# A change to a kernel

A Trainium2 kernel in Tile for eight cores. Each change is traced through the code before it is run; then its result is given, and at the end why.

## The inputs

From the reference program:

~~~python
kernel_name = 'mk_adj_preln_d1_adj_r2_580e47'
_drawn_inputs = setup_float32
def setup_float32(seed: int=0):
    np.random.seed(seed)
    _w = jnp.asarray
    def _rec_inputs():
        import jax
        import jax.numpy as jnp
        _gk = jax.random.key(0)
        x = -9.806e-05 + 1 * jax.random.normal(jax.random.fold_in(_gk, 1), (2048, 128), jnp.float32)
        _a = jax.random.bernoulli(jax.random.fold_in(_gk, 2), 0.0078125, (2048, 2048))
        _a = jnp.logical_or(_a, jnp.eye(2048, dtype=bool))
        _af = _a.astype(jnp.float32)
        _af = _af * jax.random.uniform(jax.random.fold_in(_gk, 3), (2048, 2048), jnp.float32, 0.05, 1)
        adj = _af
        return (x, adj)
    x, adj = _rec_inputs()
    def _L0_gnn_setup():
        import jax, jax.numpy as jnp
        import numpy as np
        N_NODE = 2048
        N_FEA_IN = 128
        N_FEA_OUT = 128
        key = jax.random.key(0)
        k_x, k_a, k_w, k_att = jax.random.split(key, 4)
        stdv_w = 1.0 / np.sqrt(N_FEA_OUT)
        stdv_a = 1.0 / np.sqrt(2 * N_FEA_OUT)
        X = jax.random.normal(k_x, (N_NODE, N_FEA_IN), dtype=jnp.float32)
        A = jax.random.uniform(k_a, (N_NODE, N_NODE), dtype=jnp.float32)
        W = jax.random.uniform(k_w, (N_FEA_IN, N_FEA_OUT), minval=-stdv_w, maxval=stdv_w, dtype=jnp.float32)
        a = jax.random.uniform(k_att, (1, 2 * N_FEA_OUT), minval=-stdv_a, maxval=stdv_a, dtype=jnp.float32)
        return {'X': X, 'A': A, 'W': W, 'a': a}
    _L0_gnn_all = _L0_gnn_setup()
    _L0_gnn_in = {k: v for k, v in _L0_gnn_all.items() if k in ('W', 'a')}
    del _L0_gnn_all
    return {'x': x, 'adj': adj, 'L0_gnn_W': _L0_gnn_in['W'], 'L0_gnn_a': _L0_gnn_in['a']}
def setup_float32(seed=0):
    import zlib
    import numpy as np
    out = dict(_drawn_inputs(seed))
    spreads = {}
    factors = {}
    for name, (base, spread) in spreads.items():
        noise = np.random.default_rng([zlib.crc32(name.encode()), seed]).standard_normal(out[name].shape)
        drawn = base * np.exp(spread * noise) if base else spread * noise
        out[name] = jnp.asarray(drawn.astype(out[name].dtype))
    for name, factor in factors.items():
        out[name] = (out[name] * factor).astype(out[name].dtype)
    return out
def setup_inputs():
    return {k: jnp.asarray(v).astype(jnp.bfloat16) for k, v in setup_float32(0).items()}
~~~

## The kernel

This version passes the check below.

~~~python
import concourse.bass as bass
from concourse import mybir
from concourse.libnrt import PhysicalAddress, get_dma_mask_from_physical, logical_to_physical_core_id
from concourse.masks import make_identity
A = mybir.AluOpType
AF = mybir.ActivationFunctionType
BF = mybir.dt.bfloat16
F32 = mybir.dt.float32
GROUPS = [list(range(8))]
CORES = ("core_a", "core_b", "hbm")
def input_shard_spec():
    return {"x": (CORES, None), "adj": (CORES, None)}
def kernel(tc, ins, outs):
    nc = tc.nc
    x, adj, W, a = ins["x"], ins["adj"], ins["L0_gnn_W"], ins["L0_gnn_a"]
    out = outs[0]
    NT = 16
    with (
        tc.sbuf_pool(name="sb", bufs=1) as p,
        tc.sbuf_pool(name="wk", bufs=3) as wk,
        tc.tile_pool(name="ps", bufs=1, space=bass.MemoryType.PSUM) as pp,
        tc.manual_schedule(),
    ):
        nc.scalar.preload_act_table_set("natural_log_exp_and_others")
        xs = p.tile([128, 2, 128], BF, name="xs")
        nc.sync.dma_start(out=xs[:].rearrange("p k f -> p (k f)"), in_=x.rearrange("(p k) f -> p (k f)", k=2))
        wt = p.tile([128, 128], BF, name="wt")
        nc.sync.dma_start(out=wt[:], in_=W[:, :])
        ar = p.tile([1, 256], BF, name="ar")
        nc.gpsimd.dma_start(out=ar[:], in_=a[:, :])
        adjv = adj.rearrange("(p k) i -> p k i", k=2)
        an = []
        for c in range(4):
            anc = p.tile([128, 2, 512], BF, name="an%d" % c)
            halves = [anc[:, k, :] for k in range(2)]
            if c == 0:
                halves = [p.tile([128, 512], BF, name="an0_%d" % k)[:] for k in range(2)]
                for k in range(2):
                    nc.sync.dma_start(out=halves[k], in_=adjv[:, k, 0:512])
            elif c < 3:
                nc.sync.dma_start(out=anc[:], in_=adjv[:, :, c * 512 : (c + 1) * 512])
            an.append([h.rearrange("p (r q m) -> p r q m", q=128, m=2) for h in halves])
        warm = p.tile([128, 128], BF, name="warm")
        nc.vector.memset(warm[:], 0.0)
        def pieces(r):
            if r == 3:
                return [slice(0, 256)]
            if r < 4:
                return [slice(0, 128), slice(128, 256)]
            return [slice(c, c + 64) for c in (0, 128, 64, 192)]
        slots = [range(0, 1), range(1, 3), range(3, 6), range(6, 8)]
        O = [p.tile([128, len(rs), 256], BF, name="O%d" % i) for i, rs in enumerate(slots)]
        for o in O:
            nc.vector.memset(o[:], 0.0)
        ident = p.tile([128, 128], BF, name="ident")
        make_identity(nc, ident[:])
        epst = p.tile([128, 1], F32, name="epst")
        nc.gpsimd.memset(epst[:], 1e-5)
        one1 = p.tile([1, 1], BF, name="one1")
        nc.gpsimd.memset(one1[:], 1.0)
        sall = p.tile([128, NT, 2], F32, name="sall")
        XW = p.tile([128, NT, 128], BF, name="XW")
        B0 = p.tile([128, 8, 128], BF, name="B0")
        B1 = [p.tile([128, 8, 64], BF, name="B1_%d" % h) for h in range(2)]
        with tc.collective(
            replica_groups=GROUPS, shared_outs=[sall[:], XW[:], B0[:], B1[0][:], B1[1][:], *(o[:] for o in O)], sems=8
        ) as cc:
            def bcast(k, dst, src):
                inc = cc.remote_dma_broadcast_einops(dst, src, remote_sem=cc.sems[k], repeat="R p f -> S p R f")
                cc.wait_inc(cc.sems[k], inc, acquire=[dst])
            psd = pp.tile([128, 128], F32, name="psd", tag="b")
            def spin(n, psd):
                for _ in range(n):
                    nc.tensor.matmul(psd[:], warm[:], warm[:], start=True, stop=True)
            AT = p.tile([128, NT, 256], BF, name="AT")
            psAs = {}
            def tpose(c, qs, ks=(0, 1)):
                if c not in psAs:
                    psAs[c] = pp.tile([128, 4, 256], BF, name="psA", tag=["t3", "m1", "b1", "m0"][c])
                for q in qs:
                    for k in ks:
                        nc.tensor.transpose(
                            psAs[c][:, q, k * 128 : (k + 1) * 128], an[c][k][:, q // 2, :, q % 2], ident[:]
                        )
            def tevac(c, copy):
                copy(out=AT[:, c * 4 : c * 4 + 4, :], in_=psAs[c][:])
            st = p.tile([128, 2, 6], F32, name="st")
            mv = p.tile([128, 2, 2], F32, name="mv")
            hb = [p.tile([128, 128], BF, name="hb%d" % t) for t in range(2)]
            hT = [p.tile([128, 128], BF, name="hT%d" % t) for t in range(2)]
            wT = p.tile([128, 128], BF, name="wT")
            acol = p.tile([128, 2], BF, name="acol")
            wa = p.tile([128, 2], BF, name="wa")
            rstd = p.tile([128, 2], F32, name="rstd")
            lnv = p.tile([128, 2], F32, name="lnv")
            so = p.tile([128, 2, 2], F32, name="so")
            for t in range(2):
                nc.vector.bn_stats(out=st[:, t, :], in_=xs[:, t, :])
            for t in range(2):
                nc.vector.bn_aggr(out=mv[:, t, :], in_=st[:, t, :])
            for t in range(2):
                nc.vector.tensor_scalar(
                    out=hb[t][:], in0=xs[:, t, :], scalar1=mv[:, t, 0:1], scalar2=0.0, op0=A.subtract, op1=A.max
                )
            spin(20, psd)
            psw = pp.tile([128, 128], BF, name="psw", tag="m0")
            nc.tensor.transpose(psw[:], wt[:], ident[:])
            nc.scalar.copy(out=wT[:], in_=psw[:])
            pst = [pp.tile([128, 128], BF, name="pst%d" % t, tag=["t0", "t2"][t]) for t in range(2)]
            psa = pp.tile([128, 4], F32, name="psa", tag="m1")
            for h in range(2):
                nc.tensor.matmul(psa[:, h : h + 1], ar[0:1, h * 128 : (h + 1) * 128], one1[:], start=True, stop=True)
            nc.scalar.copy(out=acol[:], in_=psa[:, 0:2])
            nc.scalar.activation(out=lnv[:], in_=mv[:, :, 1], func=AF.Ln, bias=epst[:])
            nc.scalar.activation(out=rstd[:], in_=lnv[:], func=AF.Exp, scale=-0.5)
            spin(2, psd)
            for t in range(2):
                nc.tensor.transpose(pst[t][:], hb[t][:], ident[:])
                nc.vector.tensor_copy(out=hT[t][:], in_=pst[t][:])
            psa2 = pp.tile([128, 4], F32, name="psa2", tag="b1")
            nc.tensor.matmul(psa2[:, 0:2], wT[:], acol[:], start=True, stop=True)
            nc.scalar.copy(out=wa[:], in_=psa2[:, 0:2])
            tpose(0, range(4), [0])
            psS = pp.tile([128, 2, 2], F32, name="psS", tag="t1")
            for t in range(2):
                nc.tensor.matmul(psS[:, t, :], hT[t][:], wa[:], start=True, stop=True)
            nc.vector.tensor_tensor(
                out=so[:], in0=psS[:], in1=rstd[:].unsqueeze(2).to_broadcast([128, 2, 2]), op=A.mult
            )
            bcast(0, sall[:].rearrange("p (r k) h -> p r (k h)", k=2), so[:].rearrange("p k h -> p (k h)"))
            nc.vector.memset(anc[0:1, 0, 0:1], 0.0)
            nc.sync.dma_start(out=anc[:], in_=adjv[:, :, 1536:])
            Po = p.tile([128, 2], BF, name="Po")
            nc.scalar.activation(out=Po[:], in_=so[:, :, 1], func=AF.Exp, scale=0.99)
            E2o = p.tile([128, 2], F32, name="E2o")
            nc.scalar.activation(out=E2o[:], in_=so[:, :, 1], func=AF.Exp, scale=0.01)
            tpose(0, range(4), [1])
            tevac(0, nc.vector.tensor_copy)
            psx = pp.tile([128, 2, 128], F32, name="psx", tag="t2")
            for t in range(2):
                nc.tensor.matmul(psx[:, t, :], hT[t][:], wt[:], start=True, stop=True)
            xwo = p.tile([128, 2, 128], BF, name="xwo")
            nc.vector.tensor_tensor(
                out=xwo[:], in0=psx[:], in1=rstd[:].unsqueeze(2).to_broadcast([128, 2, 128]), op=A.mult
            )
            tpose(1, range(4))
            tevac(1, nc.vector.tensor_copy)
            tpose(2, [0])
            Qb = p.tile([128, NT], BF, name="Qb")
            Qc = p.tile([128, NT], F32, name="Qc")
            Pe = p.tile([128, NT], F32, name="Pe")
            E2 = p.tile([128, NT], F32, name="E2")
            nc.scalar.activation(out=Qb[:], in_=sall[:, :, 0], func=AF.Exp, scale=0.99)
            nc.scalar.activation(out=Pe[:], in_=sall[:, :, 1], func=AF.Exp)
            nc.scalar.activation(out=E2[:], in_=sall[:, :, 1], func=AF.Exp, scale=0.01)
            nc.scalar.activation(out=Qc[:], in_=sall[:, :, 0], func=AF.Exp, scale=0.99)
            Qbc = p.tile([128, 2048], BF, name="Qbc")
            for c in range(4):
                psq = pp.tile([128, 512], F32, name="psq", tag=["t0", "t1", "t2", "b"][c])
                for q in range(4):
                    t = c * 4 + q
                    nc.tensor.matmul(
                        psq[:, q * 128 : (q + 1) * 128], Qb[:, t : t + 1].to_broadcast([128, 128]), ident[:],
                        start=True, stop=True,
                    )
                w = 256 if c == 0 else 512
                for o in range(0, 512, w):
                    nc.scalar.copy(out=Qbc[:, c * 512 + o : c * 512 + o + w], in_=psq[:, o : o + w])
            tpose(2, [1, 2, 3])
            Pbc = p.tile([128, 256], BF, name="Pbc")
            def pbc():
                psp = pp.tile([128, 256], F32, name="psp", tag="m1")
                for k in range(2):
                    nc.tensor.matmul(
                        psp[:, k * 128 : (k + 1) * 128], Po[:, k : k + 1].to_broadcast([128, 128]), ident[:],
                        start=True, stop=True,
                    )
                nc.scalar.copy(out=Pbc[:], in_=psp[:])
            G = p.tile([128, NT, 2048], BF, name="G")
            GT = p.tile([128, 2, NT, 128], BF, name="GT")
            order = [(0, 0, 2), (1, 0, 2), (0, 2, 4), (1, 2, 4), (0, 4, 8), (1, 4, 8), (2, 0, 8)]
            order += [(0, 8, 16), (1, 8, 16), (2, 8, 16)] + [(u, 0, 16) for u in range(3, NT)]
            for u, lo, hi in order:
                nc.vector.tensor_scalar(
                    out=G[:, u, lo * 128 : hi * 128], in0=Qbc[:, lo * 128 : hi * 128], scalar1=Pe[:, u : u + 1],
                    scalar2=E2[:, u : u + 1], op0=A.mult, op1=A.max,
                )
            psH = {}
            def mains(k, tiles, bank, lo=0, hi=128):
                w = hi - lo
                psm = pp.tile([128, 512], F32, name="psm", tag=bank)
                for u in range(NT):
                    for j, t in enumerate(tiles):
                        nc.tensor.matmul(
                            psm[:, j * w : (j + 1) * w], G[:, u, t * 128 : (t + 1) * 128],
                            AT[:, u, k * 128 + lo : k * 128 + hi],
                            start=u == 0 and j == 0, stop=u == NT - 1, skip_group_check=True,
                        )
                return psm
            class Unit:
                def __init__(self, psm, n, gt, att=None):
                    self.psm, self.n, self.gt = psm[:, :n], n, gt
                    tiles = [wk.tile([128, 512], F32, name=nm) for nm in ("ab", "rc", "sg")]
                    self.ab, self.rc, self.sg = (t[:, :n] for t in tiles)
                    self.att = wk.tile([128, 512], BF, name="att", bufs=4)[:, :n] if att is None else att
                def abs(self):
                    nc.scalar.activation(out=self.ab, in_=self.psm, func=AF.Abs)
                def ln(self):
                    nc.scalar.activation(out=self.rc, in_=self.ab, func=AF.Ln)
                def exp(self):
                    nc.scalar.activation(out=self.rc, in_=self.rc, func=AF.Exp, scale=-2.0)
                def mul(self):
                    nc.vector.tensor_tensor(out=self.sg, in0=self.psm, in1=self.gt, op=A.mult)
                def out(self):
                    nc.vector.scalar_tensor_tensor(
                        out=self.att, in0=self.rc, scalar=3e38, in1=self.sg, op0=A.min, op1=A.mult
                    )
            def gts(k, tiles):
                return GT[:, k, tiles[0] : tiles[-1] + 1, :].rearrange("p a b -> p (a b)")
            def evac(k, tiles, psm):
                un = Unit(psm, len(tiles) * 128, gts(k, tiles))
                for step in (un.abs, un.ln, un.exp, un.mul, un.out):
                    step()
                return un.att
            def bmm(tiles, att, psB):
                for j, t in enumerate(tiles):
                    nc.tensor.matmul(
                        psB[:], att[:, j * 128 : (j + 1) * 128], XW[:, t, :], start=t == 0, stop=t == NT - 1,
                    )
            def hmm(kk, Bh, h, part):
                for k, r in part:
                    if (k, h) not in psH:
                        psH[k, h] = pp.tile([128, 64], F32, name="psH", tag=["t2", "t3", "b", "t1"][2 * k + h])
                    nc.tensor.matmul(
                        psH[k, h][:], AT[:, 2 * r + kk, k * 128 : (k + 1) * 128], Bh(r),
                        start=kk == 0 and r == 0, stop=kk == 1 and r == 7, skip_group_check=True,
                    )
            def hmm0(part):
                for kr in part:
                    for h in range(2):
                        hmm(0, lambda r: B0[:, r, h * 64 : (h + 1) * 64], h, [kr])
            krs = [(k, r) for k in range(2) for r in range(8)]
            def bout(k, psB, lo, hi, sem, Ball):
                Bs = p.tile([128, hi - lo], BF, name="Bs%d" % sem)
                nc.vector.tensor_scalar(
                    out=Bs[:], in0=psB[:, lo:hi], scalar1=E2o[:, k : k + 1], scalar2=None, op0=A.mult
                )
                bcast(sem, Ball[:], Bs[:])
            g0 = [list(range(c * 4, c * 4 + 4)) for c in range(4)]
            g1 = g0[:3] + [[12, 13], [14], [15]]
            ps0 = [pp.tile([128, 512], F32, name="ps0_%d" % c, tag="t%d" % c) for c in range(4)]
            for n, (u, lo, hi) in enumerate(order):
                for t in range(lo, hi):
                    nc.tensor.matmul(
                        ps0[t // 4][:, (t % 4) * 128 : (t % 4 + 1) * 128], G[:, u, t * 128 : (t + 1) * 128],
                        AT[:, u, 0:128], start=u == 0 and t % 4 == 0, stop=u == NT - 1, skip_group_check=True,
                    )
                if n == 1:
                    pbc()
                    tevac(2, nc.scalar.copy)
                if 2 <= n < 6:
                    tpose(3, [n - 2])
                if n == 5:
                    tevac(3, nc.scalar.copy)
            bcast(1, XW[:].rearrange("p (r k) f -> p r (k f)", k=2), xwo[:].rearrange("p k f -> p (k f)"))
            for k in range(2):
                for t in range(NT):
                    nc.gpsimd.tensor_scalar(
                        out=GT[:, k, t, :], in0=Pbc[:, k * 128 : (k + 1) * 128], scalar1=Qc[:, t : t + 1],
                        scalar2=1.0, op0=A.mult, op1=A.max,
                    )
            psB0 = pp.tile([128, 128], F32, name="psB0", tag="b1")
            at0 = [evac(0, g0[c], ps0[c]) for c in range(4)]
            m = [mains(1, g1[0], "m0")]
            bmm(g0[0], at0[0], psB0)
            bmm(g0[1], at0[1], psB0)
            m.append(mains(1, g1[1], "m1"))
            bmm(g0[2], at0[2], psB0)
            bmm(g0[3], at0[3], psB0)
            bout(0, psB0, 0, 128, 2, B0)
            psB1 = pp.tile([128, 128], F32, name="psB1", tag="b1")
            at1 = [evac(1, g1[0], m[0])]
            m.append(mains(1, g1[2], "t0"))
            bmm(g1[0], at1[0], psB1)
            at1.append(evac(1, g1[1], m[1]))
            m.append(mains(1, g1[3], "t1"))
            at1.append(evac(1, g1[2], m[2]))
            bmm(g1[1], at1[1], psB1)
            m.append(mains(1, g1[4], "m0"))
            at1.append(evac(1, g1[3], m[3]))
            ma = mains(1, [15], "m1", 0, 64)
            mb = mains(1, [15], "t0", 64, 128)
            att15 = wk.tile([128, 512], BF, name="att", bufs=4)
            un = Unit(m[4], 128, gts(1, [14]))
            ua = Unit(ma, 64, GT[:, 1, 15, 0:64], att15[:, 0:64])
            ub = Unit(mb, 64, GT[:, 1, 15, 64:128], att15[:, 64:128])
            for step in (
                un.abs, un.ln, ua.abs, un.exp, ua.ln, ub.abs, ua.exp, ub.ln, ub.exp,
                un.mul, ua.mul, un.out, ub.mul, ua.out, ub.out,
            ):
                step()
            bmm(g1[2], at1[2], psB1)
            bmm(g1[3], at1[3], psB1)
            hmm0(krs[:4])
            bmm(g1[4], un.att, psB1)
            hmm0(krs[4:13])
            bmm(g1[5], att15, psB1)
            hmm0(krs[13:])
            for h in range(2):
                bout(1, psB1, h * 64, h * 64 + 64, 3 + h, B1[h])
            spin(20, pp.tile([128, 128], F32, name="psd2", tag="m0"))
            own = O[0][:, 0, :].rearrange("p (k f) -> p k f", k=2)
            for h in range(2):
                hmm(1, lambda r: B1[h][:, r, :], h, krs)
                for k in range(2):
                    fs = slice(h * 64, h * 64 + 64)
                    nc.vector.tensor_tensor(out=own[:, k, fs], in0=psH[k, h][:], in1=xs[:, k, fs], op=A.add)
            for arm in tc.SwitchCoreId([mybir.EngineType.Pool]):
                rank = arm.logical % 8
                base = arm.logical - rank
                phys = [logical_to_physical_core_id(base + r, arm.node_id_4) for r in range(8)]
                masks = [get_dma_mask_from_physical(phys[r], phys[0]) for r in range(8)]
                if rank:
                    dst = PhysicalAddress.from_phys(phys[0])
                    g = next(i for i, rs in enumerate(slots) if rank in rs)
                    for cols in pieces(rank):
                        cc.remote_dma(
                            O[g][:, rank - slots[g][0], cols], O[0][:, 0, cols], remote_sem=cc.sems[4 + g],
                            pid=dst.pnc, routing_id=dst.rid, dma_engine_mask=masks[rank],
                        )
                else:
                    for g, rs in list(enumerate(slots))[1:]:
                        inc = sum(bin(masks[r]).count("1") * len(pieces(r)) for r in rs)
                        cc.wait_inc(cc.sems[4 + g], inc, acquire=[O[g][:]])
            outv = out.rearrange("(r p k) f -> p r (k f)", p=128, k=2)
            for g, rs in enumerate(slots):
                nc.sync.dma_start(out=outv[:, rs[0] : rs[-1] + 1, :], in_=O[g][:])
~~~

## The check

Each version is built for the chip and then run in the instruction-level simulator with its race detector on. The run must end, and the outputs must be finite and agree with the reference within bounds. A version can fail by a data race, a semaphore race, a deadlock, NaN or inf, wrong values, a read of memory that it has not written, or a refusal by the build. The simulator fills memory that was never written with NaN and refuses most reads of bytes that still belong to an earlier tile. Tile gives a tile its slot at its first write; tiles of one tag take their slots in the order in which the code first writes them, while other ready work may be reordered; a deadlock over slots is found when the kernel is built.

## Change 1, to the kernel above

~~~diff
--- before.py
+++ after.py
@@ -163,9 +163,7 @@
                         psq[:, q * 128 : (q + 1) * 128], Qb[:, t : t + 1].to_broadcast([128, 128]), ident[:],
                         start=True, stop=True,
                     )
-                w = 256 if c == 0 else 512
-                for o in range(0, 512, w):
-                    nc.scalar.copy(out=Qbc[:, c * 512 + o : c * 512 + o + w], in_=psq[:, o : o + w])
+                nc.scalar.copy(out=Qbc[:, c * 512 : (c + 1) * 512], in_=psq[:])
             tpose(2, [1, 2, 3])
             Pbc = p.tile([128, 256], BF, name="Pbc")
             def pbc():
@@ -178,8 +176,8 @@
                 nc.scalar.copy(out=Pbc[:], in_=psp[:])
             G = p.tile([128, NT, 2048], BF, name="G")
             GT = p.tile([128, 2, NT, 128], BF, name="GT")
-            order = [(0, 0, 2), (1, 0, 2), (0, 2, 4), (1, 2, 4), (0, 4, 8), (1, 4, 8), (2, 0, 8)]
-            order += [(0, 8, 16), (1, 8, 16), (2, 8, 16)] + [(u, 0, 16) for u in range(3, NT)]
+            order = [(0, 0, 4), (1, 0, 4), (2, 0, 8), (3, 0, 8), (0, 4, 16), (1, 4, 16), (2, 8, 16), (3, 8, 16)]
+            order += [(u, 0, 16) for u in range(4, NT)]
             for u, lo, hi in order:
                 nc.vector.tensor_scalar(
                     out=G[:, u, lo * 128 : hi * 128], in0=Qbc[:, lo * 128 : hi * 128], scalar1=Pe[:, u : u + 1],
@@ -255,12 +253,12 @@
                         ps0[t // 4][:, (t % 4) * 128 : (t % 4 + 1) * 128], G[:, u, t * 128 : (t + 1) * 128],
                         AT[:, u, 0:128], start=u == 0 and t % 4 == 0, stop=u == NT - 1, skip_group_check=True,
                     )
-                if n == 1:
+                if n == 0:
                     pbc()
                     tevac(2, nc.scalar.copy)
-                if 2 <= n < 6:
-                    tpose(3, [n - 2])
-                if n == 5:
+                if n in (1, 3):
+                    tpose(3, [n - 1, n])
+                if n == 3:
                     tevac(3, nc.scalar.copy)
             bcast(1, XW[:].rearrange("p (r k) f -> p r (k f)", k=2), xwo[:].rearrange("p k f -> p (k f)"))
             for k in range(2):
~~~

### Trace

1. The hunks in order.
   - Hunk 1: the evacuation of `psq` for c=0 becomes one 512-column ScalarE copy instead of two of 256. It touches `Qbc` and tags t0, t1, t2, b.
   - Hunk 2: `order` is rewritten. It drives the VectorE writes of `G` and the first pass of matmuls into `ps0` (tags t0..t3).
   - Hunk 3: the trip numbers n at which `pbc()`, `tevac(2)`, `tpose(3, ...)` and `tevac(3)` are issued. It touches m1, b1, m0, `Pbc` and `AT`.
   - No semaphore, pool tag or tile shape changes.

2. Hunk 1. For c=0 the old code copied 0:256 and 256:512. The new line copies `Qbc[:, c * 512 : (c + 1) * 512]` from `psq[:]`, which is [128, 512] F32, one full 2 KiB bank. For c=1..3 the old w was 512, so those copies are unchanged. All 2048 columns of `Qbc` are still written before `G` reads them. ScalarE reads PSUM and writes BF16 to SBUF, which is legal. Nothing is lost here.

3. Hunk 2, coverage of `G`.
   - u=0 has (0,4) and (4,16), and u=1 the same.
   - u=2 has (0,8) and (8,16), and u=3 the same.
   - u=4..15 have (0,16).
   
   Every (u, t) pair occurs exactly once. The VectorE loop and the matmul loop use the same list, so each matmul reads a `G` slice written by the matching tensor_scalar. Column 16*128 = 2048 is the end, so no index goes out of bounds. Coverage of `G` closes.

4. Hunk 2, accumulation. The matmul flag is `start=u == 0 and t % 4 == 0`. The bank is `ps0[t // 4]`, so t=0..3 go to t0, t=4..7 to t1, t=8..11 to t2 and t=12..15 to t3. Correctness needs the u=0, t%4==0 matmul to be the first one in each bank. The question is whether the new order still gives that.
   - n=0, (0,0,4): t=0 has start=True on t0, and t=1..3 find clear bits and overwrite. Bank t0 is correct.
   - n=1, (1,0,4): adds into t0.
   - n=2, (2,0,8): t=0..3 add into t0. Then t=4..7 write t1 with u=2, so start=False. No u=0 matmul has touched t1 under `ps0_1` yet.
   - n=3, (3,0,8): the same, and t=4..7 again write t1 with start=False.
   - n=4, (0,4,16): u=0, t=4 has start=True on t1.

5. What n=4 does to t1. A matmul with start set clears the written bits over the whole 2 KiB bank in the quadrants it writes and overwrites its own columns, as the Trainium skill's PSUM page states. So t=4 overwrites columns 0:128. Then t=5, 6, 7 (start=False, bits now clear) overwrite columns 128:512 with the u=0 product. The sums left there by u=2 and u=3 are gone from all four tiles. Step 3 shows that u=2 and u=3 occur for t=4..7 only at n=2 and n=3, so they are never added again.

6. Is the old order free of this? There (0,4,8) and (1,4,8) precede (2,0,8), so u=0 opens t1 first. The defect therefore comes from moving (2,0,8) and (3,0,8) ahead of (0,4,16). For t2 and t3 the new order is sound: (0,4,16) sets start at t=8 and t=12 before (1,4,16) and (2,8,16) arrive.

7. State of t1 at n=2. The last tile on that tag is `psq` for c=1. Its four matmuls each have start=True, so each clears the bits of the bank and sets its own 128 columns. After q=3 only columns 384:512 have bits set. At n=2 the writes for t=4, 5, 6 overwrite, while t=7 adds to the old broadcast values of `psq`. Those values are finite, and step 5 wipes the result before `evac` reads it. Could the simulator refuse this add as a read of an earlier tile's bytes? The bits are set there, so an accumulate does consume old data; whether the refusal rule covers a matmul's own accumulate is not settled by the printed lines. `skip_group_check=True` also turns off the group check, so that check is not the likely place to stop.

8. Size of the loss. Each `ps0_1` value sums over 2048 nodes, and 256 of them are missing. The adjacency has density 1/128 plus the diagonal, so about 17 terms per row, of which about 2 are dropped. `un.out` computes `rc * sg`, which is GT divided by the sum, so tiles 4..7 of `at0` rise by very roughly 15 percent, unevenly by row. On the core whose own nodes are in tiles 2 and 3, the diagonal term of its k=0 nodes (tile 2) is lost as well.

9. Path to the output. `bmm(g0[1], at0[1], psB0)` adds a quarter of `psB0` from those tiles. `B0` is broadcast and `hmm(0, ...)` uses it for half of the nodes. The attention path is not small beside `xs`: it sums 2048 weighted `XW` rows and then about 17 `B` rows. The systematic error is a couple of percent of a large term, with more on individual rows. About 15 remaining terms per row make an all-zero sum very unlikely. The result stays finite.

10. Hunk 3.
    - n=0 issues `pbc()` and `tevac(2, nc.scalar.copy)`. `tpose(2, [1, 2, 3])` stands earlier, so `psAs[2]` is complete. `pbc` takes m1 after `psA` of c=1, whose `tevac(1, ...)` is already written.
    - n=1 gives `tpose(3, [0, 1])` and n=3 gives `tpose(3, [2, 3])`, so all four q are covered.
    - `tevac(3)` follows at n=3 after those transposes. `AT[:, 12:16]` is first needed at u=12, far later. `AT[:, 8:12]` is written at n=0 and read from u=8.
    - m0 held `psw`, already copied to `wT`.
    
    No slot cycle arises: every earlier holder has its reader written before the new first write.

11. Ordering between engines. The `G` writes, the `ps0` matmuls and the copies are tracked tile accesses with the same kinds of producer and consumer as before. The two writes of t1 in steps 4 and 5 are both TensorE, whose matmuls complete in program order, so the overwrite is deterministic and is not a race.

12. Weighing. The certain fault is the late start on bank t1: u=2 and u=3 vanish from tiles 4..7 on every schedule. The possible earlier stop is the accumulate of t=7 onto `psq` leftovers, if the simulator treats it as a stale read. The rest closes. The forecast is finite but wrong output, with a small chance that the bound absorbs an error of a few percent.

Verdict before the run: it gives wrong values (chance of passing: 6 in 100).

### Result

The version read memory that it had not written, or went out of bounds.

~~~text
concourse.bass_interp.WorkerFailure: Worker process crashed during simulation: 1 (exit code 1), 2 (exit code 1), 3 (exit code 1), 4 (exit code 1), 5 (exit code 1), 6 (exit code 1), 7 (exit code 1), 8 (exit code 1)
Worker 1 raised RuntimeError: Attempt to read data for psum tensor ps0_1_312 (id: 17) accessed memory that's potentially conflicting with
- psq_264 (line 159, id: 13)
(The other workers' errors are in this exception's `raised`, and on stderr.)
~~~

## Trying a fix

Steps 4 and 5 found the late start, and step 7 the possible refusal: `ps0_1_312` (id 17) inherits tag t1 from `psq_264` (id 13, allocated at line 159), likely c=1. Entry `(2, 0, 8)` accumulates before any start. The start must follow each bank's first entry.

~~~diff
--- before.py
+++ after.py
@@ -252,5 +252,6 @@
                     nc.tensor.matmul(
                         ps0[t // 4][:, (t % 4) * 128 : (t % 4 + 1) * 128], G[:, u, t * 128 : (t + 1) * 128],
-                        AT[:, u, 0:128], start=u == 0 and t % 4 == 0, stop=u == NT - 1, skip_group_check=True,
+                        AT[:, u, 0:128], start=t % 4 == 0 and u == next(v for v, s, e in order if s <= t < e),
+                        stop=u == NT - 1, skip_group_check=True,
                     )
                 if n == 0:
~~~

For t=4 the first covering entry is `(2, 0, 8)`, so start falls at u=2; for t=0, 8 and 12 it stays at u=0. Each bank is opened once, its other three tiles overwrite on clear bits, and the remaining 15 products add. The last product is still u=15. Slots, copies and the coarser order are unchanged. The remaining risk is a second fault hidden behind the crash, and hunk 3 shows none. Chance of passing: 94 in 100.

The patched version passed the check.

The run confirms that moving the start to the first covering entry in `order` closes the refusal, and that the outputs agree; no chip ran it. The patch cures the fault, adds no ordering and keeps all three hunks, none tested alone. "Entry `(2, 0, 8)` accumulates before any start" holds for t1 only, since t0 was started at n=0, and of that entry's t1 matmuls only t=7 adds. `mains` keeps its fixed u order.

## Why change 1 failed

The rule is the one on the Trainium skill's PSUM page: a matmul without `first_mm` adds where the written bit is set and overwrites where it is clear. The check's text supplies the refusal, since an add reads bytes that still belong to the earlier tile.

Before the change `(0, 4, 8)` preceded `(2, 0, 8)`, so u=0 opened t1 and `start=u == 0 and t % 4 == 0` held by order alone.

By that page a chip is harmed too: the late start at u=0 drops the u=2 and u=3 terms of tiles 4..7, without any error (not run).

The trace in hindsight. Step 7 found the very access, "t=7 adds to the old broadcast values of `psq`", then left it open as "not settled by the printed lines". The check's own text with the printed message settles it: the simulator "refuses most reads of bytes that still belong to an earlier tile", and an add reads its destination. At n=2 that comes before the u=0 start at n=4, so the refusal precedes any comparison of values. Step 12 therefore ranked the faults backwards, with the lost sums first and the refused add as merely "possible".

Step 8's account of what the late start loses holds, including the diagonal term on the core whose own nodes are in tiles 2 and 3. The percentages in steps 8 and 9 are estimates, not run.

The lost sums are real in the failing version; the patched version does not have them, since t1 starts at its first matmul.

To carry over. When the order of accumulating matmuls changes while `start` is tied to a fixed loop index, find the first matmul issued in each PSUM bank; if it lacks `start`, work out which columns' bits the bank's earlier tiles left set, because an add there reads old data and, under this check, fails before any value is compared. Even where every bit is clear, a `start` issued later in that bank drops those sums gathered before it, in the quadrants it writes, that it or a later matmul without `start` writes again.
